# A change to a kernel

A Trainium2 kernel in raw Bass. Each change is traced through the code before it is run; then its result is given, and at the end why.

## The inputs

From the reference program:

~~~python
kernel_name = 'mk_decoder_preln_d2_seqx_r4_7eca59'
~~~

The reference program's inputs, by name, type and shape:

~~~text
x: float32 [2, 1024, 256]
ctx_768: float32 [2, 154, 192]
L0_attn_Wqkv: float32 [16, 256, 48]
L0_attn_bqkv: float32 [16, 48]
L0_attn_Wout: float32 [256, 256]
L0_attn_bout: float32 [256]
L0_xattn_Wq: float32 [256, 1024]
L0_xattn_Wk: float32 [192, 1024]
L0_xattn_Wv: float32 [192, 1024]
L0_xattn_Wo: float32 [1024, 256]
L0_xattn_bo: float32 [256]
L0_ffn_w_shared_in: float32 [256, 512]
L0_ffn_w_shared_out: float32 [256, 256]
L0_ffn_w1_shared: float32 [256, 512]
L0_ffn_w2: float32 [8, 256, 256]
L0_ffn_w_gate: float32 [256, 8]
L0_ffn_gate_bias: float32 [8]
L1_attn_w_i: float32 [256, 256]
L1_attn_w_f: float32 [256, 256]
L1_attn_w_g: float32 [256, 256]
L1_attn_w_o: float32 [256, 256]
L1_attn_nw_i: float32 [256]
L1_attn_nw_f: float32 [256]
L1_attn_nw_g: float32 [256]
L1_attn_nw_o: float32 [256]
L1_attn_g_norm_w: float32 [256]
L1_xattn_Wq: float32 [256, 256]
L1_xattn_bq: float32 [256]
L1_xattn_Wk: float32 [192, 256]
L1_xattn_bk: float32 [256]
L1_xattn_Wv: float32 [192, 256]
L1_xattn_bv: float32 [256]
L1_xattn_Wo: float32 [256, 256]
L1_xattn_bo: float32 [256]
L1_ffn_W_in: float32 [256, 256]
L1_ffn_b_in: float32 [256]
L1_ffn_W_gate: float32 [256, 8]
L1_ffn_b_gate: float32 [8]
L1_ffn_W1: float32 [8, 256, 1024]
L1_ffn_b1: float32 [8, 1024]
L1_ffn_W2: float32 [8, 1024, 256]
L1_ffn_b2: float32 [8, 256]
L1_ffn_W_out: float32 [256, 256]
L1_ffn_b_out: float32 [256]
~~~

## The kernel

This version passes the check below. Parts that the changes do not touch are left out, as marked.

~~~python
from contextlib import ExitStack
import concourse.bass as bass
from concourse import mybir
ALU = mybir.AluOpType
ACT = mybir.ActivationFunctionType
AX = mybir.AxisListType
F32 = mybir.dt.float32
F32R = mybir.dt.float32r
BF16 = mybir.dt.bfloat16
U32 = mybir.dt.uint32
P = 128
B = 2
# ... lines 13 to 15 left out
NT = N // P
ST = S // P
KD = D // P
H = 16
DH = D // H
M = 154
# ... lines 22 to 25 left out
VW = 32
# ... lines 27 to 31 left out
def raw(ap):
    return ap.bitcast(F32) if ap.dtype == F32R else ap
class Signal:
    def __init__(self, sem):
        self.sem = sem
        self.base = 0
    def at(self, n):
        return self.base + n
# ... lines 40 to 43 left out
        self.sem, self.base, self.n = signal.sem, signal.base, 0
# ... lines 45 to 47 left out
class Core:
# ... lines 49 to 53 left out
        self.ident = self.sb(ctx, "ident", [P, P], F32)
# ... lines 55 to 58 left out
        self.ps = ctx.enter_context(nc.psum_tensor("ps", [P, 8, 512], F32))
        self.rowstat = Measure(self, ctx)
    def sb(self, ctx, name, shape, dt):
        return ctx.enter_context(self.nc.sbuf_tensor(self.once(name), shape, dt))
# ... lines 63 to 67 left out
    def sig(self, name):
        if name not in self.signals:
            k = len(self.signals)
            if k == len(self.semaphores):
                self.semaphores.append(Signal(self.ctx.enter_context(self.nc.semaphore(f"signal{k}"))))
            self.signals[name] = self.semaphores[k]
        return self.signals[name]
    def own_sig(self, name):
        return Signal(self.ctx.enter_context(self.nc.semaphore(name)))
# ... lines 77 to 111 left out
        self.xn = c.sb(ctx, name + "_xn", [P, NT, D], F32)
# ... lines 113 to 135 left out
                                  ALU.subtract, ALU.mult).then_inc(s["xn"].sem, 1)
    def vector_xt(self, dve, xt):
        for g in range(NT // 4):
            dve.wait_ge(self.s["turned"].sem, self.s["turned"].at(2 * g + 2))
# ... lines 140 to 147 left out
            act.wait_ge(self.s["turned"].sem, self.s["turned"].at(2 * g + 1))
# ... lines 149 to 156 left out
                        pe.wait_ge(self.s["xn"].sem, self.s["xn"].at(t + 1))
                    last = pe.transpose(c.ps[:, 2 * g + k, P * j:P * j + P], self.xn[:, t, P * k:P * k + P],
                                        c.ident[:, :])
                last.then_inc(self.s["turned"].sem, 1)
# ... lines 161 to 163 left out
    def done(self, turned=True):
# ... lines 165 to 168 left out
    nc, ps = c.nc, c.ps
# ... lines 170 to 172 left out
        def sb(name, shape, dt=F32):
            return c.sb(ctx, "fr_" + name, shape, dt)
# ... lines 175 to 179 left out
        xn, xt = attention.o_tok, sb("xt", [P, KD, N])
        full, rest = sb("full", [P, 2, 512]), sb("rest", [P, 2, 512])
# ... lines 182 to 185 left out
        measured, averaged, eps_in, rooted, inverted, shifted, normal, turned, c_turned, c_set, xt_act, xt_dve = (
            c.sig("fr_" + k) for k in ("measured", "averaged", "eps_in", "rooted", "inverted", "shifted", "normal",
                                       "turned", "c_turned", "c_set", "xt_act", "xt_dve"))
        mm, s_full, s_high, s_rest, s_mid, s_low, v_set = (
            c.sig("fr_" + k) for k in ("mm", "full", "high", "rest", "mid", "low", "v_set"))
# ... lines 191 to 194 left out
        NS = len(steps)
# ... lines 196 to 268 left out
                def turn(g):
                    pe.wait_ge(normal.sem, normal.at(4 * g + 4))
                    for k in range(KD):
                        for j in range(4):
                            last = pe.transpose(ps[:, 2 * g + k, P * j:P * j + P], xn[:, 4 * g + j, P * k:P * k + P],
                                                c.ident[:, :])
                        last.then_inc(turned.sem, 1)
# ... lines 276 to 310 left out
                def normalise(g):
                    act.wait_ge(eps_in.sem, eps_in.at(g + 1))
                    act.activation(sd[:, 4 * g:4 * g + 4], ve[:, 4 * g:4 * g + 4], ACT.Sqrt).then_inc(rooted.sem, 1)
                    act.wait_ge(shifted.sem, shifted.at(g + 1))
                    for t in range(4 * g, 4 * g + 4):
                        act.activation(xn[:, t, :], c.x[:, t, :], ACT.Identity, bias=shift[:, t:t + 1],
                                       scale=rstd[:, t:t + 1]).then_inc(normal.sem, 1)
# ... lines 318 to 405 left out
SUBS = [(u, half) for u in range(len(UNITS)) for half in ((0, 1) if u % 2 == 0 else (1, 0))]
SHALF = S // 2
HBLK = ST // 2
TOPS = HPU * HBLK
class SelfAttention:
    SLOTS = 3
    AREAS = 2
    EXP_BANK, EXPS = 4, 3
# ... lines 414 to 419 left out
        def sb(name, shape, dt=F32):
            return c.sb(ctx, "sa_" + name, shape, dt)
# ... lines 422 to 439 left out
        for sb in range(HBLK * SUBS[k][1], HBLK * SUBS[k][1] + HBLK):
# ... lines 441 to 469 left out
        items = []
# ... lines 471 to 537 left out
        c, ps, o_tok = self.c, self.c.ps, self.o_tok
        with ExitStack() as ctx:
            def sb(name, shape, dt=F32):
                return c.sb(ctx, "sa_" + name, shape, dt)
# ... lines 542 to 574 left out
                        sp.wait_ge(freed.sem, freed.at(use["turn", k, 0] + 1))
# ... lines 576 to 605 left out
                            pool.wait_ge(filled.sem, filled.at(use["turn", k - 2, 0] + 1))
# ... lines 607 to 648 left out
                    def turn(k, _):
                        out = take(use["turn", k, 0])
                        pe.wait_ge(s_parts.sem, s_parts.at(k + 1))
                        pe.matmul(out[0:PARTS * TOPS, 0:P], parts[:, k % 2, :, :].rearrange("p a t -> p (a t)"),
                                  c.identb[:, :], start=True, stop=True).then_inc(filled.sem, 1)
# ... lines 654 to 805 left out
def project_out(c, ct, weights, cross):
    nc, ps = c.nc, c.ps
    o_tok, out_w, wk, wv, wq, wo = weights.o_tok, weights.out_w, weights.wk, weights.wv, weights.wq, weights.wo
    W, HB, MB, OB = cross.width, cross.hb, cross.blocks, cross.outs
# ... lines 810 to 816 left out
        bo_in, turned, copied, mm, added, biased = (c.sig("po_" + k) for k in ("bo_in", "turned", "copied", "mm", "added",
                                                                               "biased"))
# ... lines 819 to 848 left out
                def turn(t):
                    if t >= 2:
                        pe.wait_ge(copied.sem, copied.at(t - 1))
                    for k in range(KD):
                        last = pe.transpose(ps[:, 2 * (t % 2), P * k:P * k + P], o_tok[:, t, P * k:P * k + P], c.ident[:, :])
                    last.then_inc(turned.sem, 1)
# ... lines 855 to 976 left out
        self.logits, self.exps, self.same, self.scored, self.rest = (
            sb("_" + k, [P, NT, E8]) for k in ("logits", "exps", "same", "scored", "rest"))
        self.pick, self.weight = sb("_pick", [P, 2, NT, E8]), sb("_weight", [P, NT, E8])
        self.col = sb("_col", [P, 5, NT])
        self.filled, self.shifted, self.exped, self.chain, self.weighted = (
            c.sig(k) for k in ("rt_logits", "rt_shifted", "rt_exp", "rt_chain", "rt_weighted"))
# ... lines 983 to 996 left out
        top, total, inverse, best, rank = (self.col[:, i, :] for i in range(5))
# ... lines 998 to 1012 left out
        for j, src in enumerate((probs, self.rest)):
# ... lines 1014 to 1037 left out
        def sb(name, shape, dt=F32):
            return c.sb_far(ctx, "hg_" + name, shape, dt)
# ... lines 1040 to 1140 left out
def ffn_shared(c, weights, rec, narrow):
    nc, ps = c.nc, c.ps
    NC, HB = N // 512, D // P
    T_BANK, O_BANK, RING = 4, 4, 3
    with ExitStack() as ctx:
        def sb(name, shape, dt=F32):
            return c.sb(ctx, "f0_" + name, shape, dt)
# ... lines 1148 to 1150 left out
        xn, w1, gate, w2 = weights.f_xn, weights.f_w1, weights.f_gate, weights.f_w2
        xh, xl = sb("xh", [P, KD, N], F32R), sb("xl", [P, KD, N], F32R)
# ... lines 1153 to 1164 left out
        s_ve, s_sd, s_rstd, s_shift, xn_dve, xn_act, turned, x_high, x_low = (c.sig("f0_" + k) for k in (
            "ve", "sd", "rstd", "shift", "xn_dve", "xn_act", "turned", "x_high", "x_low"))
# ... lines 1167 to 1278 left out
                def normal(g):
                    for j in (1, 3):
                        t = 4 * g + j
                        act.activation(xn[:, t, :], c.x[:, t, :], ACT.Identity, bias=shift[:, t:t + 1],
                                       scale=rstd[:, t:t + 1]).then_inc(xn_act.sem, 1)
                def high_x(g):
                    for k in range(KD):
                        act.wait_ge(turned.sem, turned.at(KD * g + k + 1))
                        act.activation(xh[:, k, 512 * g:512 * g + 512], ps[:, T_BANK + 2 * (g % 2) + k, :], ACT.Copy
                                       ).then_inc(x_high.sem, 1)
# ... lines 1289 to 1338 left out
                def normal(g):
                    for j in (0, 2):
                        t = 4 * g + j
                        dve.tensor_scalar(xn[:, t, :], c.x[:, t, :], mv[:, t, 0:1], rstd[:, t:t + 1],
                                          ALU.subtract, ALU.mult).then_inc(xn_dve.sem, 1)
                def low_x(g):
                    for k in range(KD):
                        a = slice(512 * g, 512 * g + 512)
                        dve.wait_ge(x_high.sem, x_high.at(KD * g + k + 1))
                        dve.tensor_tensor(xl[:, k, a], ps[:, T_BANK + 2 * (g % 2) + k, :], raw(xh[:, k, a]), ALU.subtract
                                          ).then_inc(x_low.sem, 1)
# ... lines 1350 to 1439 left out
def recurrent(c, rec, nx):
    nc, ps = c.nc, c.ps
    NW, NQ, EB = 4, 3, D // P
    RING, AHEAD, LAG = 8, 4, 13
# ... lines 1444 to 1447 left out
        def sb(name, shape, dt=F32):
            return c.sb(ctx, "hg_" + name, shape, dt)
# ... lines 1450 to 1472 left out
        def at(eng, name, n):
            eng.wait_ge(s[name].sem, s[name].at(n))
# ... lines 1475 to 1534 left out
                    last.then_inc(s["turned"].sem, 1)
# ... lines 1536 to 1572 left out
                    last.then_inc(s["back"].sem, 1)
# ... lines 1574 to 1770 left out
DM = 1024
HB = DM // P
# ... lines 1773 to 1794 left out
        self.c, self.xn, self.w_t, self.share = c, xn, w_t, share
        def sb(name, shape, dt=F32):
            return c.sb(ctx, "mp_" + name, shape, dt)
# ... lines 1798 to 1805 left out
        self.ones, self.before = sb("ones", [P, P]), sb("before", [P, P])
# ... lines 1807 to 1810 left out
        self.rest = sb("rest", [P, NT, E8])
        self.pick, self.mine = sb("pick", [P, TK, NT, E8]), sb("mine", [P, TK, NT, E8])
        self.chosen, self.cum, self.number = (sb(k, [P, E8, NT]) for k in ("chosen", "cum", "number"))
        self.base, self.count, self.tiles, self.end, self.first = (
            sb(k, [P, E8]) for k in ("base", "count", "tiles", "end", "first"))
# ... lines 1816 to 1834 left out
        self.T_BANK, self.H_BANK, self.PLACE, self.LIST = 0, 4, 0, 1
# ... lines 1836 to 1882 left out
        c, ps = self.c, self.c.ps
# ... lines 1884 to 1892 left out
                last.then_inc(self.s["turned"].sem, 1)
# ... lines 1894 to 1941 left out
        c, ps = self.c, self.c.ps
# ... lines 1943 to 1948 left out
            act.wait_ge(self.s["shifted"].sem, self.s["shifted"].at(g + 1))
# ... lines 1950 to 1959 left out
            act.wait_ge(self.s["turned"].sem, self.s["turned"].at(2 * g + k + 1))
# ... lines 1961 to 1963 left out
        c, ps = self.c, self.c.ps
# ... lines 1965 to 1977 left out
                                     ).then_inc(self.s["shifted"].sem, 1)
# ... lines 1979 to 2014 left out
        for j, src in enumerate((logits, self.rest[:, :, :])):
# ... lines 2016 to 2093 left out
def moe_experts(c, tokens, results, b1_cols, share, w_out, b_out):
    nc, ps = c.nc, c.ps
    TURN, MID, OUT = (0, 7), 1, 5
    with ExitStack() as ctx:
# ... lines 2098 to 2112 left out
        turned, h_high, h_low, w_high, w_low, mm, s_full, high, low, out, added, biased = (c.sig(k) for k in (
            "me_turned", "me_h_high", "me_h_low", "me_w_high", "me_w_low", "me_mm", "me_full", "me_high", "me_low",
            "me_out", "me_added", "me_biased"))
# ... lines 2116 to 2122 left out
        with nc.Block() as block:
            @block.sync
            def _(sp):
                pr.sync_loads(sp, w_out, b_out)
                pr.sync_stores(sp, tokens, b1_cols)
                for u in range(TILES):
                    e = sp.value_load(pr.expert[0:1, u:u + 1], min_val=0, max_val=E8 - 1)
                    def weights(q):
# ... lines 2131 to 2136 left out
                        else:
                            r0 = DM // 2 * (q - 2)
                            src = c.arg["L1_ffn_W2"][bass.ds(e, 1), r0:r0 + DM // 2, :].rearrange(
# ... lines 2140 to 2153 left out
            def _(pool):
                def gather(u):
# ... lines 2156 to 2315 left out
def moe_collect(c, results, share, w_out):
    nc, ps = c.nc, c.ps
    with ExitStack() as ctx:
# ... lines 2319 to 2322 left out
        weighed, summed, turned, copied, mm, added = (c.sig(k) for k in (
            "mc_weighed", "mc_summed", "mc_turned", "mc_copied", "mc_mm", "mc_added"))
# ... lines 2325 to 2330 left out
        with nc.Block() as block:
# ... lines 2332 to 2356 left out
            def _(act):
                load(act, 1)
                def weigh(t):
                    act.wait_ge(got_in[0][t // 4].sem, got_in[0][t // 4].at(16))
                    if t >= 2:
                        act.wait_ge(summed.sem, summed.at(t - 1))
                    act.activation(part[:, t % 2, :], got[:, 0, t, :], ACT.Copy, scale=share[:, 0, t:t + 1]
                                   ).then_inc(weighed.sem, 1)
# ... lines 2365 to 2407 left out
        return nc.dram_tensor(name, shape, dt, kind="Internal").ap()
# ... lines 2409 to 2450 left out
        self.shifted, self.rooted, self.inverted = (c.sig("mo_" + k) for k in ("vareps", "std", "rstd"))
# ... lines 2452 to 2462 left out
MAIN = 128
REST = M - MAIN
QUADS = H // 4
PAIR = 2
NPAIR = NT // PAIR
class Cross:
# ... lines 2469 to 2479 left out
        self.ns = len(self.groups)
# ... lines 2481 to 2484 left out
        sb = lambda n, shape, dt=F32: c.sb(ctx, name + n, shape, dt)
# ... lines 2486 to 2498 left out
    def run(self, weights):
        room = weights.room
        c, ps, ctx = self.c, self.c.ps, self.ctx
        W, HB, MB, OB, NS, VWD, HO, RN = (self.width, self.hb, self.blocks, self.outs, self.ns, self.vw, self.ho,
# ... lines 2503 to 2505 left out
        S_BANK, T_BANK, Q_BANK, O_BANK, OUT_BANK_ = 0, 3, 5, 6, 7
        SR = 3
        TOK = PAIR * P
        sb = lambda n, shape, dt=F32: c.sb(ctx, self.name + n, shape, dt)
        xn = room[:, 10240:11264].rearrange("p (i n) -> p i n", i=4)
        xh = sb("xh", [P, 2, KD, TOK], F32R)
        xl = sb("xl", [P, 2, KD, TOK], F32R)
        qh = sb("qh", [P, 2, MB, TOK], F32R)
        ql = sb("ql", [P, 2, MB, TOK], F32R)
# ... lines 2515 to 2527 left out
        ON_ACT = (1, 3) if wide else (1,)
        ON_DVE = tuple(i for i in range(5) if i not in ON_ACT)
# ... lines 2530 to 2547 left out
        with c.nc.Block() as block:
# ... lines 2549 to 2569 left out
            def _(pe):
                def turn_x(g):
# ... lines 2572 to 2579 left out
                def queries(g, r):
# ... lines 2581 to 2591 left out
                def scores(t, s):
# ... lines 2593 to 2613 left out
                def weigh(t, r):
# ... lines 2615 to 2617 left out
                    need = {0: (0, 1, 2), 1: (3, 4)}[r] if wide else range(5)
                    for i in need:
                        wait_turned(pe, t, i)
                    for u in range(4):
                        for j in range(HO):
                            h = HO * (4 * r + u) + j
                            q = TURNS.index(h // 4)
                            pe.matmul(ps[VWD * j:VWD * j + VWD, O_BANK, P * u:P * u + P], self.vm[:, b, h, :],
                                      pt[:, q, P * (h % 4):P * (h % 4) + P], start=(u == 0), stop=False,
                                      skip_group_check=True)
                    for u in range(4):
                        h = HO * (4 * r + u)
                        q, j = divmod(h, 4)
                        last = pe.matmul(ps[:, O_BANK, P * u:P * u + P], self.vr[:, b, q, j:j + HO, :],
                                         pt[:, TURNS.index(4), P * q:P * q + P], start=False, stop=(u == 3),
                                         skip_group_check=True)
                    last.then_inc(s_o.sem, 1)
                def output(t, r):
# ... lines 2636 to 2666 left out
            def _(act):
                def high_x(g):
                    act.wait_ge(s_x.sem, s_x.at(g + 1))
                    act.activation(xh[:, g % 2, :, :].rearrange("p k r -> p (k r)"), ps[:, Q_BANK, :],
                                   ACT.Copy).then_inc(s_xh.sem, 1)
                def high_q(g, r):
# ... lines 2673 to 2684 left out
                def exp(t, s):
# ... lines 2686 to 2694 left out
                def turned(t, i):
                    act.wait_ge(s_t.sem, s_t.at(5 * t + i + 1))
                    act.activation(pt[:, i, :], ps[:, T_BANK + (5 * t + i) % 2, :], ACT.Copy).then_inc(s_ta.sem, 1)
                def high_o(t, r):
                    act.wait_ge(s_o.sem, s_o.at(RN * t + r + 1))
                    act.activation(oh[:, 512 * r:512 * r + 512], ps[:, O_BANK, :], ACT.Copy).then_inc(s_oh.sem, 1)
# ... lines 2701 to 2720 left out
            def _(dve):
                def normal(t):
                    if t >= 4:
                        dve.wait_ge(s_x.sem, s_x.at((t - 4) // PAIR + 1))
                    dve.tensor_scalar(xn[:, t % 4, :], c.x[:, t, :], ln.mv[:, t, 0:1], ln.rstd[:, t:t + 1],
                                      ALU.subtract, ALU.mult).then_inc(s_xn.sem, 1)
                def low_x(g):
                    dve.wait_ge(s_xh.sem, s_xh.at(g + 1))
                    dve.tensor_tensor(xl[:, g % 2, :, :].rearrange("p k r -> p (k r)"), ps[:, Q_BANK, :],
                                      raw(xh[:, g % 2, :, :]).rearrange("p k r -> p (k r)"), ALU.subtract).then_inc(s_xl.sem, 1)
                def low_q(g, r):
# ... lines 2732 to 2744 left out
                def highest(t, s):
                    n = NS * t + s
                    _, h, hn = groups[s]
                    dve.wait_ge(s_s.sem, s_s.at(n + 1))
                    dve.tensor_reduce(top[:, t % 2, h:h + hn],
                                      ps[:, S_BANK + n % SR, 0:M * hn].rearrange("p (h k) -> p h k", h=hn), AX.X, ALU.max,
                                      negate=True).then_inc(s_top.sem, 1)
# ... lines 2752 to 2756 left out
                def turned(t, i):
                    dve.wait_ge(s_t.sem, s_t.at(5 * t + i + 1))
                    dve.tensor_copy(pt[:, i, :], ps[:, T_BANK + (5 * t + i) % 2, :]).then_inc(s_td.sem, 1)
                def low_o(t, r):
                    dve.wait_ge(s_oh.sem, s_oh.at(RN * t + r + 1))
                    dve.tensor_tensor(ol[:, 512 * r:512 * r + 512], ps[:, O_BANK, :], raw(oh[:, 512 * r:512 * r + 512]),
                                      ALU.subtract).then_inc(s_ol.sem, 1)
# ... lines 2764 to 2827 left out
class CrossNarrow:
    Q_BANK = 5
    NCOPY = 12
    def __init__(self, c, ctx, ct, weights):
        self.c, self.ctx, self.ct, self.weights = c, ctx, ct, weights
        sb = lambda n, shape, dt=F32: c.sb(ctx, "cn_" + n, shape, dt)
        HP, TOK = H // 2, PAIR * P
# ... lines 2835 to 2838 left out
        self.zero = sb("zero", [96, 2 * M])
        self.kt, self.kth, self.ktl = sb("kt", [P, KD, B, M]), sb("kth", [P, B, KD, M], F32R), sb("ktl", [P, B, KD, M], F32R)
        self.kd = sb("kd", [96, B, HP, 2, M], F32R)
        self.vm, self.vr = sb("vm", [P, B, H, VW]), sb("vr", [P, B, QUADS, 4, VW])
        self.ve, self.sd, self.rstd = sb("ve", [P, NT]), sb("sd", [P, NT]), sb("rstd", [P, NT])
        self.xn = sb("xn", [P, 4, D])
        self.xh, self.xl = sb("xh", [P, KD, TOK], F32R), sb("xl", [P, KD, TOK], F32R)
        self.qh, self.ql = sb("qh", [P, 2, KD, TOK], F32R), sb("ql", [P, 2, KD, TOK], F32R)
        self.qd = sb("qd", [96, 2, HP, TOK], F32R)
        self.s = {k: c.own_sig("cn_" + k) for k in (
            "q_in", "o_in", "z_made", "z_in", "kmm", "k_high", "kt", "k_low", "k_set", "vmm", "rmm", "empty", "ones", "v_set",
            "r_set", "bq", "scaled", "q_high", "q_low", "o_high", "o_low", "bmm", "shifted", "rooted", "inverted", "xn",
            "x", "xh", "xl", "q", "qh", "ql", "qd", "s")}
    def arg(self, k):
        return self.c.arg[f"L1_xattn_{k}"]
    def wait(self, eng, name, n):
        eng.wait_ge(self.s[name].sem, self.s[name].at(n))
    def bank(self, m):
        return self.c.ps[:, 5 + m, :]
    def sync_keys(self, sp):
        s = self.s
        self.wait(sp, "z_made", 1)
        sp.dma_start(raw(self.kd[:, :, :, :, :]).rearrange("p b h a m -> p (b h) (a m)"),
                     self.zero[:, :].unsqueeze(1).to_broadcast([96, B * H // 2, 2 * M])).then_inc(s["z_in"].sem, 16)
# ... lines 2863 to 2866 left out
        self.wait(sp, "z_in", 16)
        for i, src, name in ((0, self.kth, "k_high"), (1, self.kth, "k_high"), (2, self.ktl, "k_low")):
            self.wait(sp, name, KD)
            for g in range(4):
                for a in range(2):
                    at = 32 * i + DH * a
                    sp.dma_start(raw(self.kd[at:at + DH, :, :, a, :]).rearrange("r b (m g) k -> r g b m k", g=4)[:, g, :, :, :],
                                 raw(src[32 * g + DH * a:32 * g + DH * a + DH, :, :, :])).then_inc(s["k_set"].sem, 16)
    def query_copies(self, eng, g, i):
        src, name = (self.ql, "ql") if i == 1 else (self.qh, "qh")
        self.wait(eng, name, g + 1)
        for u in range(4):
            eng.dma_start(raw(self.qd[32 * i:32 * i + 32, g % 2, :, :]).rearrange("r (m g) n -> r g m n", g=4)[:, u, :, :],
                          raw(src[32 * u:32 * u + 32, g % 2, :, :])).then_inc(self.s["qd"].sem, 16)
    def sync_queries(self, sp, g, parts):
        if g >= 2:
            self.wait(sp, "s", 6 * PAIR * (g - 1))
        for i in (2, 0, 1):
            if i in parts:
                self.query_copies(sp, g, i)
    def pool_keys(self, pool):
# ... lines 2888 to 2891 left out
        self.wait(pool, "empty", 2)
# ... lines 2893 to 2918 left out
                                   ALU.subtract, ALU.mult).then_inc(s["xn"].sem, 1)
    def tensor_keys(self, pe):
        s, ps, ct, w = self.s, self.c.ps, self.ct, self.weights
# ... lines 2922 to 2960 left out
    def turn_x(self, pe, g):
# ... lines 2962 to 2971 left out
    def queries(self, pe, g, m):
        TOK = PAIR * P
# ... lines 2974 to 2983 left out
    def scalar_keys(self, act):
        s, ident, w = self.s, self.c.ident, self.weights
# ... lines 2986 to 2990 left out
        for m in range(KD):
            src = self.bank(m)[:, 0:B * M].rearrange("p (b k) -> p b k", b=B)
# ... lines 2993 to 2999 left out
    def scalar_step(self, act, k):
# ... lines 3001 to 3019 left out
            act.activation(self.sd[:, 0:4], self.ve[:, 0:4], ACT.Sqrt).then_inc(s["rooted"].sem, 1)
        if k == 21:
            self.high_x(act, 0)
        if k == 23:
            self.high_q(act, 0)
        if k == 24:
            self.query_copies(act, 0, 2)
    def high_x(self, act, g):
        self.wait(act, "x", g + 1)
        act.activation(self.xh[:, :, :].rearrange("p k r -> p (k r)"), self.c.ps[:, self.Q_BANK, :], ACT.Copy
                       ).then_inc(self.s["xh"].sem, 1)
    def high_q(self, act, g):
        TOK = PAIR * P
        self.wait(act, "q", g + 1)
        if g == 0:
            self.wait(act, "bq", 1)
        if g >= 2:
            self.wait(act, "qd", 16 * self.NCOPY * (g - 1))
        for m in range(KD):
            last = act.activation(self.qh[:, g % 2, m, :], self.c.ps[:, self.Q_BANK, TOK * m:TOK * m + TOK], ACT.Identity,
                                  bias=self.bq[:, m:m + 1])
        last.then_inc(self.s["qh"].sem, 1)
    def vector_step(self, dve, k):
        s, mv = self.s, self.c.rowstat.mv
        if k == 18:
            dve.wait_ge(self.c.rowstat.averaged.sem, self.c.rowstat.averaged.at(4))
            dve.tensor_scalar(self.ve[:, 0:4], mv[:, 0:4, 1], EPS, None, ALU.add).then_inc(s["shifted"].sem, 1)
        if k == 19:
            self.wait(dve, "rooted", 1)
# ... lines 3049 to 3051 left out
        if k == 24:
            self.low_q(dve, 0)
    def low_x(self, dve, g):
        self.wait(dve, "xh", g + 1)
        dve.tensor_tensor(self.xl[:, :, :].rearrange("p k r -> p (k r)"), self.c.ps[:, self.Q_BANK, :],
                          raw(self.xh[:, :, :]).rearrange("p k r -> p (k r)"), ALU.subtract).then_inc(self.s["xl"].sem, 1)
    def low_q(self, dve, g):
        TOK = PAIR * P
        self.wait(dve, "qh", g + 1)
        for m in range(KD):
# ... lines 3062 to 3067 stand in the diff
        sb = lambda n, shape, dt=F32: c.sb(self.ctx, "cn_" + n, shape, dt)
        S_BANK, SR, T_BANK, O_BANK, OUT_BANK_ = 0, 3, 3, 6, 7
        groups = [(8 * m + a, n) for m in range(2) for a, n in ((0, 3), (3, 3), (6, 2))]
# ... lines 3071 to 3077 stand in the diff
        rinv = sb("rinv", [P, H])
        on = sb("on", [P, D])
# ... lines 3080 to 3092 stand in the diff
            else:
                eng.wait_ge(s_td.sem, s_td.at(len(ON_DVE) * t + ON_DVE.index(i) + 1))
        with c.nc.Block() as block:
            @block.sync
            def _(sp):
                for g in range(1, NPAIR):
# ... lines 3099 to 3109 stand in the diff
                    n = NS * t + s
                    h, hn = groups[s]
                    b, g, i = t // ST, t // PAIR, t % PAIR
                    if n == 0:
                        pe.wait_ge(k_set.sem, k_set.at(16 * 24))
                    if s == 0 and i == 0:
                        pe.wait_ge(s_qd.sem, s_qd.at(16 * NCOPY * (g + 1)))
                    if n >= SR:
                        pe.wait_ge(s_exp.sem, s_exp.at(n - SR + 1))
                    while hn:
                        a = min(2 - h % 2, hn)
                        at = M * (h - groups[s][0])
                        last = pe.matmul(ps[:, S_BANK + n % SR, at:at + M * a], qd[:, g % 2, h // 2, P * i:P * i + P],
                                         kd[:, b, h // 2, h % 2:h % 2 + a, :], start=(at == 0), stop=(hn == a),
                                         skip_group_check=True)
                        h, hn = h + a, hn - a
                    last.then_inc(s_s.sem, 1)
                def turn(t, i):
# ... lines 3128 to 3144 stand in the diff
                    b = t // ST
                    if t:
                        pe.wait_ge(s_ol.sem, s_ol.at(t))
                    for i in range(5):
                        wait_turned(pe, t, i)
                    for u in range(4):
                        for j in range(4):
                            pe.matmul(ps[VW * j:VW * j + VW, O_BANK, P * u:P * u + P], vm[:, b, 4 * u + j, :],
                                      pt[:, u, P * j:P * j + P], start=(u == 0), stop=False, skip_group_check=True)
# ... lines 3154 to 3157 left out
                def back(t):
# ... lines 3159 to 3166 left out
                def again(t):
                    pe.wait_ge(s_on.sem, s_on.at(t + 1))
                    for k in range(KD):
                        last = pe.transpose(ps[:, O_BANK, P * k:P * k + P], on[:, P * k:P * k + P], c.ident[:, :])
                    last.then_inc(s_again.sem, 1)
                def output(t):
                    pe.wait_ge(s_ol.sem, s_ol.at(t + 1))
                    terms = [(k, a, w) for k in range(KD) for a, w in ((oh, woh), (ol, woh), (oh, wol))]
                    for i, (k, a, w) in enumerate(terms):
# ... lines 3176 to 3203 stand in the diff
                    n = NS * t + s
                    h, hn = groups[s]
# ... lines 3206 to 3211 stand in the diff
                    last.then_inc(s_exp.sem, 1)
                def turned(t, i):
                    act.wait_ge(s_t.sem, s_t.at(5 * t + i + 1))
                    act.activation(pt[:, i, :], ps[:, T_BANK + (5 * t + i) % 2, :], ACT.Copy).then_inc(s_ta.sem, 1)
                def raw_o(t):
                    act.wait_ge(s_o.sem, s_o.at(t + 1))
                    act.activation(oraw[:, :], ps[:, O_BANK, :], ACT.Copy).then_inc(s_raw.sem, 1)
                def high_o(t):
                    act.wait_ge(s_again.sem, s_again.at(t + 1))
# ... lines 3221 to 3243 stand in the diff
                    if t >= 4:
                        dve.wait_ge(s_x.sem, s_x.at((t - 4) // PAIR + 1))
                    dve.tensor_scalar(xn[:, t % 4, :], c.x[:, t, :], c.rowstat.mv[:, t, 0:1], self.rstd[:, t:t + 1],
                                      ALU.subtract, ALU.mult).then_inc(s_xn.sem, 1)
                def highest(t, s):
                    n = NS * t + s
                    h, hn = groups[s]
                    dve.wait_ge(s_s.sem, s_s.at(n + 1))
                    dve.tensor_reduce(top[:, t % 2, h:h + hn],
                                      ps[:, S_BANK + n % SR, 0:M * hn].rearrange("p (h k) -> p h k", h=hn), AX.X, ALU.max,
                                      negate=True).then_inc(s_top.sem, 1)
                def turned(t, i):
                    dve.wait_ge(s_t.sem, s_t.at(5 * t + i + 1))
                    dve.tensor_copy(pt[:, i, :], ps[:, T_BANK + (5 * t + i) % 2, :]).then_inc(s_td.sem, 1)
                def normalise(t):
# ... lines 3259 to 3261 left out
                    src = ps[:, OUT_BANK_, :].rearrange("p (h e) -> p h e", e=VW)
# ... lines 3263 to 3266 left out
                def low_o(t):
                    dve.wait_ge(s_oh.sem, s_oh.at(t + 1))
                    dve.tensor_tensor(ol[:, :, :].rearrange("p k q -> p (k q)"), ps[:, O_BANK, 0:D],
                                      raw(oh[:, :, :]).rearrange("p k q -> p (k q)"), ALU.subtract).then_inc(s_ol.sem, 1)
# ... lines 3271 to 3275 left out
                        c.rowstat.tile(dve, t - 1, s_add, t)
                    if t == NT - 1:
                        c.rowstat.tile(dve, t, s_add, NT)
# ... lines 3279 to 3311 stand in the diff
            s.passed(n)
_INS = [
    "x",
# ... lines 3315 to 3358 left out
def kernel(**inputs):
# ... lines 3360 to 3365 left out
    for name in _INS:
        a = _np.ascontiguousarray(inputs[name])
        arrays[f"in_{name}_dram"] = a
        arg[name] = nc.dram_tensor(f"in_{name}_dram", a.shape, _mybir.dt.from_np(a.dtype), kind="ExternalInput").ap()
# ... lines 3370 to 3373 left out
~~~

## The check

Each version is built for the chip and then run in the instruction-level simulator with its race detector on. The run must end, and the outputs must be finite and agree with the reference within bounds. A version can fail by a data race, a semaphore race, a deadlock, NaN or inf, wrong values, a read of memory that it has not written, or a refusal by the build. The simulator fills memory that was never written with NaN and refuses most reads of bytes that still belong to an earlier tile.

## Change 1, to the kernel above

~~~diff
--- before.py
+++ after.py
@@ -3062,6 +3062,68 @@
             last = dve.scalar_tensor_tensor(self.ql[:, g % 2, m, :], self.c.ps[:, self.Q_BANK, TOK * m:TOK * m + TOK],
                                             self.bq[:, m:m + 1], raw(self.qh[:, g % 2, m, :]), ALU.add, ALU.subtract)
         last.then_inc(self.s["ql"].sem, 1)
+    def order(self):
+        ns, act_turns = 6, (1, 3)
+        per_head = lambda s: 2 if s in (2, 5) else 3
+        work, last = {}, {}
+        def add(item, engine, span, after):
+            kind = item[0], engine
+            work[item] = engine, span, after + ([last[kind]] if kind in last else [])
+            last[kind] = item
+        for t in range(NT):
+            for s in range(ns):
+                n = ns * t + s
+                after = [("exp",) + divmod(n - 3, ns)] if n >= 3 else []
+                if s == 0 and t % PAIR == 0 and t:
+                    after.append(("laid", t // PAIR, 0))
+                add(("scores", t, s), "PE", 0.09 * per_head(s), after)
+                add(("highest", t, s), "DVE", 0.1 + 0.155 * per_head(s), [("scores", t, s)])
+                add(("exp", t, s), "ACT", 0.06 + 0.28 * per_head(s),
+                    [("highest", t, s)] + ([("turn", t - 2, 4)] if s == 0 and t >= 2 else []))
+            add(("gather", t, 0), "POOL", 1.0, [("exp", t, ns - 1)] + ([("turn", t - 2, 4)] if t >= 2 else []))
+            for i in range(5):
+                n = 5 * t + i - 2
+                after = [("exp", t, (2, 3, 5, 6)[i] - 1) if i < 4 else ("gather", t, 0)] + ([("turned",) + divmod(n, 5)] if n >= 0 else [])
+                add(("turn", t, i), "PE", 0.42, after + ([("weigh", t - 1, 0)] if i == 0 and t else []))
+                add(("turned", t, i), "ACT" if i in act_turns else "DVE", 0.5 if i in act_turns else 0.6, [("turn", t, i)])
+            add(("weigh", t, 0), "PE", 2.35, [("turned", t, i) for i in range(5)] + ([("low_o", t - 1, 0)] if t else []))
+            add(("raw", t, 0), "ACT", 0.5, [("weigh", t, 0)])
+            add(("back", t, 0), "PE", 0.41, [("raw", t, 0)] + ([("add", t - 1, 0)] if t else []))
+            add(("normalise", t, 0), "DVE", 0.68, [("back", t, 0)] + ([("again", t - 1, 0)] if t else []))
+            add(("again", t, 0), "PE", 0.21, [("normalise", t, 0)] + ([("output", t - 1, 0)] if t else []))
+            add(("high_o", t, 0), "ACT", 0.32, [("again", t, 0)])
+            add(("low_o", t, 0), "DVE", 0.36, [("high_o", t, 0)])
+            add(("output", t, 0), "PE", 1.45, [("low_o", t, 0)])
+            add(("add", t, 0), "DVE", 0.9, [("output", t, 0)])
+            if t >= 4:
+                add(("normal", t, 0), "DVE", 0.36, [("turn_x", t // 2 - 2, 0)] if t >= 6 else [])
+        for g in range(1, NPAIR):
+            add(("turn_x", g, 0), "PE", 0.42, [("normal", t, 0) for t in (2 * g, 2 * g + 1) if t >= 4]
+                + ([("low_q", g - 1, 0)] if g > 1 else []))
+            add(("high_x", g, 0), "ACT", 0.5, [("turn_x", g, 0)])
+            add(("low_x", g, 0), "DVE", 0.6, [("high_x", g, 0)])
+            add(("queries", g, 0), "PE", 1.45, [("low_x", g, 0)])
+            behind = [("scores", 2 * g - 3, ns - 1)] if g >= 3 else []
+            add(("high_q", g, 0), "ACT", 0.78, [("queries", g, 0)] + behind)
+            add(("low_q", g, 0), "DVE", 0.88, [("high_q", g, 0)])
+            add(("laid", g, 0), "SP", 7.5, [("low_q", g, 0)] + behind)
+        hop = {"PE": 0.24, "DVE": 0.17, "ACT": 0.17, "SP": 0.0, "POOL": 0.3}
+        held = {"queries": 0.3, "high_q": 0.3, "high_x": 0.45, "low_x": 0.15, "raw": -0.3}
+        free, end, items = dict.fromkeys(hop, 0.0), {}, []
+        while work:
+            best = None
+            for item, (engine, span, after) in work.items():
+                if all(a in end for a in after):
+                    start = max([free[engine]] + [end[a][0] + (0.03 if end[a][1] == engine else hop[end[a][1]]) for a in after])
+                    key = start + held.get(item[0], 0.0)
+                    if best is None or key < best[0]:
+                        best = key, start, item
+            _, start, item = best
+            engine, span, _ = work.pop(item)
+            free[engine] = start + span
+            end[item] = start + span, engine
+            items.append((engine, item))
+        return items
     def run(self):
         c, ps = self.c, self.c.ps
         c.rowstat.begin()
@@ -3071,7 +3133,8 @@
         NS = len(groups)
         ON_ACT, ON_DVE = (1, 3), (0, 2, 4)
         woh, wol, bb, kd, vm, vr, xn, qd = self.woh, self.wol, self.bb, self.kd, self.vm, self.vr, self.xn, self.qd
-        p = sb("p", [P, 2, H, 160])
+        p = sb("p", [P, 2, H, M])
+        rest = sb("rest", [P, 2, H * VW])
         pt = sb("pt", [P, 5, 512])
         top = sb("top", [P, 2, H])
         oraw = sb("oraw", [P, 512])
@@ -3080,13 +3143,11 @@
         oh, ol = sb("oh", [P, KD, P], F32R), sb("ol", [P, KD, P], F32R)
         NCOPY = self.NCOPY
         k_set, s_s, s_x, s_xn, s_qd, shifted, rooted = (self.s[k] for k in ("k_set", "s", "x", "xn", "qd", "shifted", "rooted"))
-        zeroed, bset = c.sig("cn_zeroed"), c.sig("cn_bset")
+        zeroed, bset, s_rest = (c.sig("cn_" + k) for k in ("zeroed", "bset", "rest"))
         s_top, s_exp, s_t, s_ta, s_td, s_o, s_raw, s_back, s_rinv, s_on, s_again, s_oh, s_ol, s_out, s_add, s_biased = (
             c.sig("cn_s_" + k) for k in ("top", "exp", "t", "ta", "td", "o", "raw", "back", "rinv", "on", "again", "oh", "ol",
                                          "out", "add", "biased"))
-        def ahead(t):
-            g = (t + 3) // 2
-            return g if t % 2 and g < NPAIR else None
+        order = self.order()
         def wait_turned(eng, t, i):
             if i in ON_ACT:
                 eng.wait_ge(s_ta.sem, s_ta.at(len(ON_ACT) * t + ON_ACT.index(i) + 1))
@@ -3099,11 +3160,17 @@
                     self.sync_queries(sp, g, (0, 1, 2))
             @block.gpsimd
             def _(pool):
-                pool.memset(p[:, :, :, M:160], 0.0).then_inc(zeroed.sem, 1)
+                pool.memset(rest[:, :, :], 0.0).then_inc(zeroed.sem, 1)
+                pool.wait_ge(zeroed.sem, zeroed.at(1))
                 pool.wait_ge(bset.sem, bset.at(1))
                 for t in range(NT):
                     pool.wait_ge(s_xn.sem, s_xn.at(t + 1))
                     pool.tensor_tensor(c.x[:, t, :], c.x[:, t, :], bb[:, :], ALU.add).then_inc(s_biased.sem, 1)
+                    pool.wait_ge(s_exp.sem, s_exp.at(NS * t + NS))
+                    if t >= 2:
+                        pool.wait_ge(s_t.sem, s_t.at(5 * (t - 1)))
+                    pool.tensor_copy(rest[:, t % 2, :].rearrange("p (h k) -> p h k", k=VW)[:, :, 0:REST],
+                                     p[:, t % 2, :, MAIN:M]).then_inc(s_rest.sem, 1)
             @block.tensor
             def _(pe):
                 def scores(t, s):
@@ -3128,17 +3195,18 @@
                     n = 5 * t + i
                     if n >= 2:
                         wait_turned(pe, (n - 2) // 5, (n - 2) % 5)
-                    pe.wait_ge(s_exp.sem, s_exp.at(NS * t + need[min(i, 3)]))
+                    if i < 4:
+                        pe.wait_ge(s_exp.sem, s_exp.at(NS * t + need[i]))
+                    else:
+                        pe.wait_ge(s_rest.sem, s_rest.at(t + 1))
                     if i < 4:
                         for j in range(4):
                             last = pe.transpose(ps[:, T_BANK + n % 2, P * j:P * j + P], p[:, t % 2, 4 * i + j, 0:MAIN],
                                                 c.ident[:, :])
                     else:
                         for u in range(4):
-                            for j in range(4):
-                                last = pe.matmul(ps[VW * j:VW * j + VW, T_BANK + n % 2, P * u:P * u + P],
-                                                 p[:, t % 2, 4 * u + j, MAIN:MAIN + VW], c.ident[:, :], start=(u == 0),
-                                                 stop=True, skip_group_check=True)
+                            last = pe.transpose(ps[:, T_BANK + n % 2, P * u:P * u + P], rest[:, t % 2, P * u:P * u + P],
+                                                c.ident[:, :])
                     last.then_inc(s_t.sem, 1)
                 need = [min(s + 1 for s, (h, n) in enumerate(groups) if h + n >= 4 * q + 4) for q in range(QUADS)]
                 def weigh(t):
@@ -3176,28 +3244,26 @@
                         last = pe.matmul(ps[:, OUT_BANK_, 0:D], a[:, k, :], w[:, k, :], start=(i == 0),
                                          stop=(i == len(terms) - 1))
                     last.then_inc(s_out.sem, 1)
-                scores(0, 0)
-                for t in range(-1, NT + 1):
-                    g = ahead(t)
-                    for s in range(NS):
-                        if s == 0 and g is not None:
-                            self.turn_x(pe, g)
-                        soon = NS * (t + 1) + s + 1
-                        if soon < NS * NT:
-                            scores(soon // NS, soon % NS)
-                        if s == 0 and t >= 1:
-                            weigh(t - 1)
-                        if 0 <= t < NT and s < 5:
-                            turn(t, s)
-                        if s == 1 and t >= 1:
-                            back(t - 1)
-                        if s == 3 and t >= 1:
-                            again(t - 1)
-                        if s == 3 and g is not None:
-                            for m in range(KD):
-                                self.queries(pe, g, m)
-                        if s == 5 and t >= 1:
-                            output(t - 1)
+                for engine, (what, t, s) in order:
+                    if engine != "PE":
+                        continue
+                    if what == "scores":
+                        scores(t, s)
+                    elif what == "turn":
+                        turn(t, s)
+                    elif what == "weigh":
+                        weigh(t)
+                    elif what == "back":
+                        back(t)
+                    elif what == "again":
+                        again(t)
+                    elif what == "output":
+                        output(t)
+                    elif what == "turn_x":
+                        self.turn_x(pe, t)
+                    else:
+                        for m in range(KD):
+                            self.queries(pe, t, m)
             @block.scalar
             def _(act):
                 def exp(t, s):
@@ -3206,6 +3272,7 @@
                     act.wait_ge(s_top.sem, s_top.at(n + 1))
                     if s == 0 and t >= 2:
                         act.wait_ge(s_t.sem, s_t.at(5 * (t - 1)))
+                        act.wait_ge(s_rest.sem, s_rest.at(t - 1))
                     for i in range(hn):
                         last = act.activation(p[:, t % 2, h + i, 0:M], ps[:, S_BANK + n % SR, M * i:M * i + M], ACT.Exp,
                                               bias=top[:, t % 2, h + i:h + i + 1])
@@ -3221,23 +3288,21 @@
                     act.activation(oh[:, :, :].rearrange("p k q -> p (k q)"), ps[:, O_BANK, 0:D], ACT.Copy).then_inc(s_oh.sem, 1)
                 act.wait_ge(shifted.sem, shifted.at(2))
                 act.activation(self.sd[:, 4:NT], self.ve[:, 4:NT], ACT.Sqrt).then_inc(rooted.sem, 1)
-                for t in range(-1, NT + 1):
-                    g = ahead(t)
-                    for s in range(NS):
-                        if s == 0 and g is not None:
-                            self.high_x(act, g)
-                        if t + 1 < NT:
-                            if t == -1 and s == 0:
-                                act.wait_ge(zeroed.sem, zeroed.at(1))
-                            exp(t + 1, s)
-                        if s == 0 and t >= 1:
-                            raw_o(t - 1)
-                        if 0 <= t < NT and s in ON_ACT:
-                            turned(t, s)
-                        if s == 3 and t >= 1:
-                            high_o(t - 1)
-                        if s == 3 and g is not None:
-                            self.high_q(act, g)
+                for engine, (what, t, s) in order:
+                    if engine != "ACT":
+                        continue
+                    if what == "exp":
+                        exp(t, s)
+                    elif what == "turned":
+                        turned(t, s)
+                    elif what == "raw":
+                        raw_o(t)
+                    elif what == "high_o":
+                        high_o(t)
+                    elif what == "high_x":
+                        self.high_x(act, t)
+                    else:
+                        self.high_q(act, t)
             @block.vector
             def _(dve):
                 def normal(t):
@@ -3279,33 +3344,31 @@
                 dve.tensor_scalar(self.ve[:, 4:NT], c.rowstat.mv[:, 4:NT, 1], EPS, None, ALU.add).then_inc(shifted.sem, 1)
                 dve.wait_ge(self.s["o_in"].sem, self.s["o_in"].at(32))
                 dve.tensor_tensor(self.bb[:, :], ps[:, OUT_BANK_, 0:D], self.bb[:, :], ALU.add).then_inc(bset.sem, 1)
-                for t in range(-1, NT + 1):
-                    g = ahead(t)
-                    for s in range(NS):
-                        if s == 0 and g is not None:
-                            self.low_x(dve, g)
-                        if t + 1 < NT:
-                            highest(t + 1, s)
-                        if s == 0 and t >= 2:
-                            add(t - 2)
-                        if 0 <= t < NT and s in ON_DVE:
-                            turned(t, s)
-                        if s == 2 and t >= 1:
-                            normalise(t - 1)
-                        if s == 4 and t >= 1:
-                            low_o(t - 1)
-                        if s == 3 and g is not None:
-                            self.low_q(dve, g)
-                        if t == -1 and s == 2:
+                for engine, (what, t, s) in order:
+                    if engine != "DVE":
+                        continue
+                    if what == "highest":
+                        highest(t, s)
+                    elif what == "turned":
+                        turned(t, s)
+                    elif what == "normalise":
+                        normalise(t)
+                    elif what == "low_o":
+                        low_o(t)
+                    elif what == "add":
+                        add(t)
+                    elif what == "low_x":
+                        self.low_x(dve, t)
+                    elif what == "low_q":
+                        self.low_q(dve, t)
+                    else:
+                        if t == 4:
                             dve.wait_ge(rooted.sem, rooted.at(2))
                             dve.reciprocal(self.rstd[:, 4:NT], self.sd[:, 4:NT]).then_inc(self.s["inverted"].sem, 1)
-                        if t == -1 and s == 5:
                             dve.wait_ge(self.s["inverted"].sem, self.s["inverted"].at(2))
-                        if s == 5 and t + 5 < NT:
-                            normal(t + 5)
-                add(NT - 1)
+                        normal(t)
         c.rowstat.done()
-        for s, n in ((zeroed, 1), (bset, 1), (s_top, NS * NT), (s_exp, NS * NT),
+        for s, n in ((zeroed, 1), (bset, 1), (s_rest, NT), (s_top, NS * NT), (s_exp, NS * NT),
                      (s_t, 5 * NT), (s_ta, len(ON_ACT) * NT), (s_td, len(ON_DVE) * NT), (s_o, NT), (s_raw, NT), (s_back, NT),
                      (s_rinv, NT), (s_on, NT), (s_again, NT), (s_oh, NT), (s_ol, NT), (s_out, NT), (s_add, NT),
                      (s_biased, NT)):
~~~

### Trace

1. Hunks in order.
- `order()` is new. It is a list scheduler that yields (engine, item) pairs from modelled spans and dependencies.
- `p` shrinks to `[P, 2, H, M]`, and `rest` `[P, 2, 512]` in SBUF is new.
- Semaphore `cn_rest` is new, and `ahead` goes.
- Pool: the memset moves from `p[..., M:160]` to `rest`, with a self-wait on `zeroed`. Each tile gains a gather of `p[..., 128:154]` into `rest[:, t % 2]`.
- PE `turn(t, 4)`: four transposes of `rest` replace sixteen matmuls, in banks 3 and 4.
- The PE, ACT and DVE loops now follow `order`. ACT's `exp` gains a wait on `s_rest`, and its `zeroed` wait goes.
- DVE: the reciprocal of `rstd` moves to just before `normal(4)`.
- The closing list gains `(s_rest, NT)`.

2. Space and shapes. `p` falls by 2·16·6·4 = 768 bytes per partition and `rest` adds 2·512·4 = 4096, so growth is 3328 bytes. The total cannot be formed from the printed lines. `rest[:, t % 2, :]` viewed as 16 heads of 32, cut to `0:REST` = 26, matches the source `p[..., 128:154]`, which is 16 by 26. Both operands are in SBUF, so Pool may take them.

3. Does `turn(t, 4)` keep its layout? The old matmul put head 4u+j in partitions 32j..32j+31, columns 128u..128u+127. Transposing `rest[:, t % 2, P * u:P * u + P]` puts column 32j+k at partition 32j+k, in the same token columns. Columns 26 to 31 of each head come from the memset, and the gather never writes them. The values are the same.

4. Who writes `rest` before its first read? The memset increments `zeroed`, Pool waits for `zeroed.at(1)`, then gather 0 writes and increments `s_rest`. PE waits for `s_rest.at(t + 1)`. The self-wait is needed because the Trainium skill says consecutive Pool instructions do not order the eight cores. For reuse at t=2, Pool waits for `s_t.at(5)`, which is turn(0,4) complete; at a middle t=6 it waits for 25, turn(4,4). Reuse of `p`: exp(2,0) waits for `s_t.at(5)` and `s_rest.at(1)`, covering both readers of slot 0. Columns M..159 no longer exist and no printed line reads them.

5. Can Pool hang? Before gather t it waits for `s_xn.at(t + 1)`, which the model's "gather" does not list. For t=4: scores(4,0) follows laid 2, which follows low_q 2 and so turn_x 2, which follows normal 4 and normal 5. So normal t always precedes exp(t,5). For t below 4, `xn` is made before the block's loops. No cycle appears here.

6. Are the other real waits inside the model? Scores wait for exp n−3 and `turn` for turned n−2; both are modelled. `need` works out as 2, 3, 5, 6, which matches the tuple. `normal(6)` waits for `s_x` at 2, which is turn_x 1, modelled as `t // 2 - 2`. `weigh(t)` waits for `s_ol.at(t)`, modelled as low_o(t−1). The bodies of `turn_x`, `back` and part of `normalise` are left out; the modelled edges raw, add and again cover the buffers of `back` and `normalise`. A schedule in topological order does not deadlock on these.

7. Buffers formerly protected by the fixed order. `pt`: turn(t,0) follows weigh(t−1) on PE, and the skill says matmuls complete in program order, so `s_t` implies the earlier reads are done. `oh`/`ol`: again(t) follows output(t−1) on PE. `oraw`: weigh(t) needs low_o(t−1), hence back(t−1). Bank 6 is held by weigh, raw, again, high_o and low_o in a chain. Bank 5: turn_x g follows low_q g−1 in the model. `rstd[:, 4:NT]` is made before `normal(4)`, the first item of its kind. These stand.

8. The shared counter `qd`. Each pair's twelve DMAs add 192 in all. PE waits `s_qd.at(16 * NCOPY * (g + 1))` at scores(2g,0). Question: can pair g+1's increments arrive before pair g's have all landed?
- SP runs `sync_queries` for g = 1, 2, ... and never waits for `qd` itself.
- For g=2 it waits for `s` at 6·2·1 = 12, scores(1,5), and for `qh` at 3 (copies 2 and 0).
- `high_q(2)` waits for `q` at 3 and `qd` at 192, which only covers pair 0.

9. What ordered this in the earlier version? There turn_x g stood at step t = 2g−3, s=0. scores(2g−2,0) had been issued one slot earlier, with `soon = NS * t + 6`. For g=2, scores(2,0) waited for `qd` 384 before turn_x 2 on the same queue, so `qh` 3, and every copy of pair 2, came after all of pair 1 had landed.

10. The new order for g=1: turn_x 1 has no predecessor and starts at 0.0, tied with scores(0,0). The strict `<` keeps the first inserted item, scores(0,0). So pair 1 still follows the wait for 192.

11. The new order for g=2: turn_x 2 needs normal 4, normal 5 and low_q 1. scores(2,0) needs `("laid", 1, 0)`, whose span is 7.5 after low_q 1. From low_q 1, turn_x 2, high_x, low_x and queries take about 0.42+0.5+0.6+1.45 plus hops, near 4, well inside 7.5 unless queueing delays them. So turn_x 2 and queries 2 go ahead of scores(2,0) on PE. `behind` is empty for g=2, so high_q 2 has no later predecessor either.

12. Follow pair 2's first copies. Their waits are scores(1,5), which needs only pair 0, and `qh` 3, which needs queries 2 and `qd` 192. Neither implies that pair 1 landed. SP may issue pair 2 while pair 1 is in flight, and both increment `qd`. PE's wait for 384 can then be met by 192 from pair 0 plus a mixture. The skill states this case: with two DMAs in flight on one semaphore, later completions fill the count. It also says completion is not FIFO per issuing engine, so SP's queue order does not close it. A middle pair, g=4: `behind` is scores(5,5), which waits for pair 2 only, so pair 3 may still be open.

13. Weighing. The layout, `rest`, Pool and buffer-reuse checks close. The one open place is `s_qd`: two groups of increments that nothing orders can meet one wait at scores(2,0). The detector would be expected to report it before any stale `qd` gives wrong values. The doubt is whether it counts DMAs of one SP queue as ordered, and whether the left-out lines of `turn_x` add a wait. The forecast is a semaphore race on `qd`.

Verdict before the run: it fails with a semaphore race (chance of passing: 36 in 100).

### Result

The version failed with a semaphore race.

~~~text
SemaphoreRace: PE (I-13589) waits for semaphore $192 cn_qd >= 384, which can be met by SP (I-13199) (incremented it to 208), SP (I-13200) (incremented it to 224), SP (I-13201) (incremented it to 240), SP (I-13202) (incremented it to 256), SP (I-13204) (incremented it to 272), SP (I-13205) (incremented it to 288), SP (I-13206) (incremented it to 304), SP (I-13207) (incremented it to 320), SP (I-13209) (incremented it to 336), SP (I-13210) (incremented it to 352), SP (I-13211) (incremented it to 368), SP (I-13212) (incremented it to 384) and also by SP (I-13202) (incremented it to 256), SP (I-13204) (incremented it to 272), SP (I-13205) (incremented it to 288), SP (I-13206) (incremented it to 304), SP (I-13207) (incremented it to 320), SP (I-13209) (incremented it to 336), SP (I-13210) (incremented it to 352), SP (I-13211) (incremented it to 368), SP (I-13212) (incremented it to 384), SP (
~~~

## Trying a fix

Steps 8 to 12 of the trace found this. The PE wait for `cn_qd` >= 384 is scores(2,0); I-13199 to I-13212 are pair 1's twelve increments, 208 to 384. The alternative set omits 208 to 240, and its remainder is cut. Pair 2 must start after pair 1 lands.

~~~diff
--- before.py
+++ after.py
@@ -2880,4 +2880,6 @@
                           raw(src[32 * u:32 * u + 32, g % 2, :, :])).then_inc(self.s["qd"].sem, 16)
     def sync_queries(self, sp, g, parts):
+        if g >= 1:
+            self.wait(sp, "qd", 16 * self.NCOPY * g)
         if g >= 2:
             self.wait(sp, "s", 6 * PAIR * (g - 1))
~~~

SP now waits for 192·g before pair g's first copy, so each later increment follows all those counted by scores(2g,0), and by high_q(g+1). Pair g−1 is already issued when SP waits, so no cycle appears; g = 1 relies on pair 0's full 192, which scores(0,0) also demands. `order` and `rest` stay. The remaining risks are the space total, unprinted waits in `turn_x` or `back`, and a second race the first one hid. Chance of passing: 85 in 100.

The patched version passed the check.

The run confirms the added wait in `sync_queries`; the patched version was not run on a chip. It cures the race: SP issues pair g only once `qd` has reached 192·g. It gives up the overlap between one pair's copies and the next's. "Pair 2 must start after pair 1 lands" holds for one shared semaphore; a semaphore per `qd` slot, with the waits recounted, should serve too. `order()` and `rest` stay.

## Why change 1 failed

A wait for at least a count of DMA increments is safe from a DMA increment that it did not count only if that increment is ordered after the wait, or after the increments that the wait counted. The Trainium skill's page "DMA: Bandwidth & Descriptors" gives the reason: DMAs in flight on one semaphore can fill a count early. Before the change, PE's own queue put `scores(2,0)` ahead of `turn_x` 2. A chip could read stale `qd` bytes (not run). The printed part of the message names only pair 1's increments. That pair 2's are in the cut part is inferred: a set without 208 to 240 needs later increments to reach the count, and ordering pair 2 after pair 1 removed the report.

The trace in hindsight. Steps 11 and 12 decided it, with step 9 naming the lost protection; their numbers (t = 2g−3, 384, 12, 192, 0.42+0.5+0.6+1.45) recount correctly.

False: step 4, "The self-wait is needed because the Trainium skill says consecutive Pool instructions do not order the eight cores". The page's hazard is a read of partitions that another core wrote; memset and gather both start at partition 0 over all 128, so each core revisits its own. The reason fails; no run shows whether the checker needs the wait.

Step 5's `xn` below tile 4 and step 6's `turn_x` and `back` rested on left-out lines. The failing run settles both doubts of step 13: SP's queue order does not count, and no left-out wait closes the race. The patched version's pass shows that no second race lay behind it in the check. The space total of step 2 was no longer a risk at the fix: the failing version had already been built and had reached the simulator.

To carry over. When a fixed issue order gives way to a computed one, check each wait on a DMA semaphore that successive groups share: every increment that it does not count must be ordered after the wait, or after all the increments that it counts.
